# A change to a kernel

A Trainium2 kernel in raw Bass. Each change is traced through the code before it is run; then its result is given, and at the end why.

## The inputs

From the reference program:

~~~python
kernel_name = 'mk_vit_tower_cls_d1_tok_img4096_r4_efc593'
~~~

The reference program's inputs, by name, type and shape:

~~~text
x: float32 [64, 128, 64, 2]
cls_tok: float32 [1, 1, 1024]
L0_tok_log_dt: float32 [128]
L0_tok_B: float32 [128, 64, 2]
L0_tok_inv_A_real: float32 [128, 64]
L0_tok_A_imag: float32 [128, 64]
L0_attn_w_down: float32 [128, 1024]
L0_attn_b_down: float32 [128]
L0_attn_w_up: float32 [1024, 128]
L0_attn_b_up: float32 [1024]
L0_attn_gate1: float32 []
L0_attn_hy_in_w: float32 [552, 128]
L0_attn_hy_conv_w: float32 [288, 1, 7]
L0_attn_hy_conv_b: float32 [288]
L0_attn_hy_dt_bias: float32 [4]
L0_attn_hy_A_log: float32 [4]
L0_attn_hy_D: float32 [4]
L0_attn_hy_fcD_w: float32 [4, 256]
L0_attn_hy_norm_w: float32 [256]
L0_attn_hy_out_w: float32 [128, 256]
L0_ffn_base_W: float32 [1024, 1024]
L0_ffn_base_b: float32 [1024]
L0_ffn_router_W: float32 [15, 1024]
L0_ffn_router_b: float32 [15]
L0_ffn_A: float32 [8, 16, 1024]
L0_ffn_B: float32 [8, 1024, 16]
L0_ffn_expert_map: int32 [15]
~~~

## The kernel

This version passes the check below. Parts that the changes do not touch are left out, as marked.

~~~python
from contextlib import ExitStack
import numpy as np
import concourse.bass as bass
from concourse import mybir
F32 = mybir.dt.float32
F32R = mybir.dt.float32r
I32 = mybir.dt.int32
ALU = mybir.AluOpType
ACT = mybir.ActivationFunctionType
AX = mybir.AxisListType
P = 128
PI = float(np.pi)
EPS = 1e-5
ROUND = float(1.5 * 2 ** 23)
# ... lines 15 to 17 left out
class Step:
    def __init__(self, sem, per, unit=1):
        self.sem, self.per, self.unit = sem, per, unit
    def after(self, eng, n, j=None):
        if isinstance(n, int) and n < 0:
            return
        j = self.per if j is None else j
        eng.wait_ge(self.sem, (n * self.per + j) * self.unit)
def build(nc, x, cls_tok, log_dt, tok_B, inv_A_real, A_imag, w_down, b_down, w_up, b_up, gate1, in_w,
          conv_w, conv_b, dt_bias, A_log, hy_D, fcD_w, norm_w, out_w, base_W, base_b, router_W, router_b,
          lora_A, lora_B, expert_map, out, pairs=64):
    CS, NHT, NST, _ = x.shape
    DM, HID = w_down.shape
    KC = HID // P
# ... lines 32 to 36 left out
    NE, RK, _ = lora_A.shape
    NR = router_W.shape[0]
    FW = HID + P + NR + 1
    HALF = HID // 2
    OB = 3 * P
# ... lines 42 to 48 stand in the diff
        def sb(name, shape, dt=F32, ctx=None):
            return (ctx or keep).enter_context(nc.sbuf_tensor(name, shape, dt))
        def sem(name):
            return keep.enter_context(nc.semaphore(name))
        w_hi = sb("w_hi", [P, KC, FW], F32R)
        w_lo = sb("w_lo", [P, KC, FW], F32R)
        wdT = sb("wdT", [P, KC, DM])
        wu_hi = sb("wu_hi", [P, HID], F32R)
        wu_lo = sb("wu_lo", [P, HID], F32R)
        lb_hi = sb("lb_hi", [P, HID], F32R)
        lb_lo = sb("lb_lo", [P, HID], F32R)
# ... lines 60 to 63 left out
        owT = sb("owT", [P, 2, DM])
        ident = sb("ident", [P, P])
        earlier = sb("earlier", [P, P], F32R)
# ... lines 67 to 75 stand in the diff
        negA = sb("negA", [P, NH])
        Dbc = sb("Dbc", [P, NH])
        bdn = sb("bdn", [P, 1])
# ... lines 79 to 85 left out
        TP, TQ, TJR, TJI = slice(0, 16), slice(16, 32), slice(32, 48), slice(51, 67)
        TSR, TSI, NTAB = slice(48, 51), slice(67, 70), 70
        TCOS, TSIN = slice(32, 51), slice(51, 70)
        tables = nc.dram_tensor("tables", (NHT // 2, P, 2, NTAB), F32, kind="Internal").ap()
        T = sb("T", [P, 2, HID])
        HB = sb("HB", [P, 2, HID])
        Mt = sb("Mt", [P, 2 * NH, CS])
# ... lines 93 to 98 stand in the diff
                return sb(name, shape, dt, tmp)
            stage = [T[:, 0, :], T[:, 1, :], HB[:, 0, :], HB[:, 1, :], ts("st4", [P, HID])[:, :], ts("st5", [P, HID])[:, :]]
            NS = len(stage)
            inw_s = ts("inw_s", [P, 4, P])
            bc_s = ts("bc_s", [P, P])
            dt_s = ts("dt_s", [2 * NH, P])
            fc_s = ts("fc_s", [NH, DIN])
            ow_s = ts("ow_s", [P, DIN])
            nw = ts("nw", [P, 2])
            alog = ts("alog", [P, NH])
            gate = ts("gate", [P, 1])
            gt0 = ts("gt0", [P, 1])
            emap = ts("emap", [P, NR], I32)
            emf = ts("emf", [P, NR])
# ... lines 113 to 119 stand in the diff
            ai_s = ts("ai_s", [P, NST])
            ar_s = ts("ar_s", [P, NST])
            b_s = ts("b_s", [P, NST, 2])
            dup = ts("dup", [P, 4, NST, 2])
            par = ts("par", [P, 4, NHT])
            ldt = ts("ldt", [P, NHT])
            lst = ts("lst", [P, 35])
            lsp = ts("lsp", [P, 35])
# ... lines 128 to 139 stand in the diff
            vim = Mt[:, :, :].rearrange("p a b -> p (a b)").rearrange("p (c h n) -> p c h n", c=2, h=HCH)
            px, py = (dup[:, 2 * k:2 * k + 2].rearrange("p a n r -> p (a n r)").rearrange("p (h n) -> p h n", h=HCH)
                      for k in range(2))
            pieces = [("w", o) for o in range(5)] + [("b", 0)] + [("w", o) for o in range(5, KC)] + \
                     [("A", 0), ("r", 0), ("d", 0), ("u", 0)]
            def tsem(name):
                return tmp.enter_context(nc.semaphore(name))
            s_ld = [tsem(f"s_ld{i}") for i in range(NS)]
            s_small, s_wt, s_hi, s_lo = tsem("s_small"), tsem("s_wt"), tsem("s_hi"), tsem("s_lo")
# ... lines 149 to 161 stand in the diff
                loaded.append(count[n % NS])
            jobs = [([inw_s[:, 2, :], inw_s[:, 3, :]], P, wx[:, :].rearrange("p (a b) -> p a b", a=2), None, 1.0, -1),
                    ([inw_s[:, 0, :], inw_s[:, 1, :]], P, wz[:, :].rearrange("p (a b) -> p a b", a=2), None, 1.0, -1),
# ... lines 165 to 169 left out
            for n, (kind, o) in enumerate(pieces):
                rows = NR if kind == "r" else P
                for g in range(2):
                    ks = slice(4 * g, 4 * g + 4)
                    src = [stage[n % NS][0:rows, (4 * g + k) * P:(4 * g + k + 1) * P] for k in range(4)]
                    if kind in "wAr":
                        at = {"w": PLACE[o % KC] * P, "A": HID, "r": HID + P}[kind]
                        jobs.append((src, rows, w_hi[:, ks, at:at + rows], w_lo[:, ks, at:at + rows], 1.0, n))
                    elif kind == "d":
                        jobs.append((src, rows, wdT[:, ks, :], None, 1.0, n))
                    else:
                        hi, lo = (wu_hi, wu_lo) if kind == "u" else (lb_hi, lb_lo)
                        hi, lo = (w[:, 512 * g:512 * g + 512].rearrange("p (a b) -> p a b", a=4) for w in (hi, lo))
                        jobs.append((src, rows, hi, lo, al1[:, 0:1] if kind == "u" else 1.0, n))
# ... lines 184 to 190 stand in the diff
                def small(dst, src):
                    sp.dma_start(dst, src).then_inc(s_small, 16)
                sp.dma_start(ldt[:, :], log_dt.unsqueeze(0).broadcast_to([P, NHT])).then_inc(s_first, 16)
                sp.dma_start(ai_s[:, :], A_imag).then_inc(s_first, 16)
                sp.dma_start(ar_s[:, :], inv_A_real).then_inc(s_first, 16)
                sp.dma_start(b_s[:, :, :], tok_B).then_inc(s_first, 16)
                small(inw_s[:, :, :], in_w[0:4 * P, :].rearrange("(a p) d -> p a d", p=P))
                small(dt_s[:, :], in_w[2 * DIN + 2 * DST:2 * DIN + 2 * DST + 2 * NH, :])
                small(fc_s[:, :], fcD_w)
                small(ow_s[:, :], out_w)
                small(nw[:, 0:1], norm_w[0:P].unsqueeze(1))
                small(nw[:, 1:2], norm_w[P:DIN].unsqueeze(1))
                cwr = conv_w.rearrange("c a k -> c (a k)")
# ... lines 204 to 211 stand in the diff
                small(alog[:, :], A_log.unsqueeze(0).broadcast_to([P, NH]))
# ... lines 213 to 218 stand in the diff
                    small(cwb[32 * k:32 * k + DST, :], cwr[DIN + DST * k:DIN + DST * (k + 1), :])
                    small(cbb[32 * k:32 * k + DST, :], conv_b[DIN + DST * k:DIN + DST * (k + 1)].unsqueeze(1))
                for c in range(CHUNKS):
                    sp.wait_ge(s_tab, 2 * c + 2)
# ... lines 223 to 228 stand in the diff
            def _(pool):
                pool.memset(bc_s[:, :], 0.0).then_inc(s_zero, 1)
                pool.memset(cwb[:, :], 0.0).then_inc(s_zero, 1)
# ... lines 232 to 239 left out
                for b in range(2):
                    r = slice(CS * b, CS * (b + 1))
                    pool.wait_ge(s_masks, 1 + 4 * b)
                    for dst, cols, sign in ((earlier0, r, 1), (later0, r, -1), (m_gt, slice(0, CS), 1),
                                            (m_lt, slice(0, CS), -1)):
                        pool.affine_select(out=dst[r, cols], in_=ones[r, 0:CS], compare_op=ALU.is_gt, fill=0.0,
# ... lines 246 to 248 left out
                                   base=0, pattern=[[-2, NST]], channel_multiplier=1).then_inc(s_consts, 1)
                pool.iota(lst_i[:, 0:16], pattern=[[1, 16]], base=0, channel_multiplier=0).then_inc(s_consts, 1)
                pool.iota(lst_i[:, 16:32], pattern=[[16, 16]], base=0, channel_multiplier=0).then_inc(s_consts, 1)
# ... lines 252 to 264 stand in the diff
                pool.memset(U[:, :, :, :], 0.0)
                links = [0]
                def link(ins):
                    links[0] += 1
                    ins.then_inc(s_chain, 1)
                    pool.wait_ge(s_chain, links[0])
                TT = pool.tensor_tensor
                pool.memset(w_hi[:, :, FW - 1:FW].bitcast(F32), 0.0)
                pool.memset(w_lo[:, :, FW - 1:FW].bitcast(F32), 0.0)
                pool.wait_ge(s_small, 16 * NSMALL)
                link(pool.tensor_copy(emf[:, :], emap[:, :]))
# ... lines 276 to 285 stand in the diff
                    al, be = (v[n][:, hs].unsqueeze(2).broadcast_to([P, HCH, 16]) for n in ("al", "be"))
                    Vr, Vi, to = vre[:, c % 2], vim[:, c % 2], tab[:, c % 2]
                    pool.wait_ge(s_vals, 4 * c + 2)
                    if c > 1:
                        pool.wait_ge(s_kept[c % 2], 16 * (c // 2))
                    TT(to[:, :, TP], Vr, al, ALU.mult)
                    TT(px, Vi, be, ALU.mult)
                    TT(to[:, :, TQ], Vr, be, ALU.mult)
                    link(TT(py, Vi, al, ALU.mult))
                    TT(to[:, :, TP], to[:, :, TP], px, ALU.add).then_inc(s_tab, 1)
                    TT(to[:, :, TQ], to[:, :, TQ], py, ALU.subtract).then_inc(s_tab, 1)
                    pool.wait_ge(s_tab, 2 * c + 2)
            @block.tensor
            def _(pe):
# ... lines 300 to 305 left out
                pe.wait_ge(s_small, 16 * NSMALL)
                for k, (src, m, _, lo, _, n) in enumerate(jobs):
                    if n >= 0:
                        pe.wait_ge(s_ld[n % NS], loaded[n])
# ... lines 310 to 313 left out
                    for c, a in enumerate(src):
# ... lines 315 to 317 left out
            def _(act):
# ... lines 319 to 322 left out
                def load(n):
                    kind, o = pieces[n]
                    st = stage[n % NS]
# ... lines 326 to 335 stand in the diff
                        dst = st.rearrange("p (a d) -> p a d", a=KC)
                    act.dma_start(dst, dram[kind](o)).then_inc(s_ld[n % NS], 16)
                for n in range(NS):
                    load(n)
                act.wait_ge(s_first, 64)
                act.activation(v["t0"][:, :], ldt[:, :], ACT.Tanh, scale=1.0 / 16).then_inc(s_tdt, 1)
                act.wait_ge(s_par, 1)
                act.activation(v["t1"][:, :], banks[7][:, P:2 * P], ACT.Exp).then_inc(s_exps, 1)
                act.wait_ge(s_sg, 1)
                act.activation(v["t0"][:, :], v["sg"][:, :], ACT.Tanh, scale=0.5).then_inc(s_trig, 1)
                act.wait_ge(s_om, 1)
                act.activation(v["t2"][:, :], v["om"][:, :], ACT.Sin).then_inc(s_trig, 1)
                act.activation(v["t3"][:, :], v["om"][:, :], ACT.Sin, scale=0.5).then_inc(s_trig, 1)
                act.wait_ge(s_masks, 9)
                act.activation(earlier[:, :], earlier0[:, :], ACT.Copy)
                act.activation(later[:, :], later0[:, :], ACT.Copy)
                nxt, k = NS, 0
                def evacuate(k, nxt):
                    src, m, dst, lo, scale, n = jobs[k]
                    act.wait_ge(s_wt, k + 1)
                    if n >= 0 and pieces[n][0] == "u":
                        act.wait_ge(s_gate, 1)
                    cols = banks[k % RING][:, 0:len(src) * m].rearrange("p (a b) -> p a b", b=m)
                    act.activation(dst, cols, ACT.Copy, scale=scale).then_inc(s_hi, 1)
                    if n >= 0 and last_job[n] == k and nxt < len(pieces):
# ... lines 361 to 363 left out
                def waves(c):
# ... lines 365 to 367 left out
                    act.activation(sinv[:, c % 2], frac[:, c % 2], ACT.Sin, scale=-TURN).then_inc(s_sin, 1)
                    act.activation(cosv[:, c % 2], absf[:, c % 2], ACT.Sin, scale=-TURN,
# ... lines 370 to 376 left out
                for c in range(CHUNKS):
                    if c % 2 == 0:
                        waves(c)
                        falls(c)
                    else:
                        falls(c)
# ... lines 383 to 393 stand in the diff
                    for _ in range(PER_CHUNK):
                        nxt = evacuate(k, nxt)
                        k += 1
# ... lines 397 to 400 left out
            def _(dve):
                cnt = [0]
                def link(ins):
                    cnt[0] += 1
                    ins.then_inc(s_dve, 1)
                    dve.wait_ge(s_dve, cnt[0])
                TT, TS, STT = dve.tensor_tensor, dve.tensor_scalar, dve.scalar_tensor_tensor
                V = {n: t[:, :] for n, t in v.items()}
                dve.wait_ge(s_consts, 6)
# ... lines 410 to 415 stand in the diff
                dve.wait_ge(s_first, 64)
                for k, src in enumerate((ai_s[:, :], ar_s[:, :], b_s[:, :, 0], b_s[:, :, 1])):
                    dve.tensor_copy(dup[:, k, :, :], src.unsqueeze(2).broadcast_to([P, NST, 2])).then_inc(s_dup, 1)
                dve.wait_ge(s_tdt, 1)
                link(TS(V["t2"], V["t0"], -1.0, 1.0, ALU.mult, ALU.add))
                link(dve.reciprocal(V["t3"], V["t2"]))
                link(STT(V["dt"], V["t0"], 1.0, V["t3"], ALU.add, ALU.mult))
# ... lines 423 to 426 left out
                link(TS(V["ar"], V["t1"], -1.0, None, ALU.mult))
                TT(V["sg"], V["ar"], V["dt"], ALU.mult).then_inc(s_sg, 1)
                def reduce(arg, k, r):
# ... lines 430 to 432 left out
                    link(TS(k, arg, 0.5 / PI, ROUND, ALU.mult, ALU.add))
                    link(TS(k, k, ROUND, None, ALU.subtract))
                    link(STT(r, k, -c1, arg, ALU.mult, ALU.add))
                    link(STT(r, k, -c2, r, ALU.mult, ALU.add))
                    link(STT(r, k, -c3, r, ALU.mult, ALU.add))
                    return TS(r, r, 3.1415925, -3.1415925, ALU.min, ALU.max)
                ai, br, bi = par[:, 0, :], par[:, 2, :], par[:, 3, :]
                link(TT(V["t4"], ai, V["dt"], ALU.mult))
                reduce(V["t4"], V["er"], V["om"]).then_inc(s_om, 1)
                dve.wait_ge(s_om, 1)
                link(TS(omt[:, :], V["om"], 0.5 / PI, None, ALU.mult))
                def phases(c):
                    hs, b = slice(c * HCH, (c + 1) * HCH), c % 2
                    every = [P, HCH, NL]
                    if c > 1:
                        dve.wait_ge(s_exp, c - 1)
                        dve.wait_ge(s_sin, 2 * (c - 1))
                    link(TT(turns[:, :, :], lsp[:, :].unsqueeze(1).broadcast_to(every),
# ... lines 451 to 458 stand in the diff
                    dve.wait_ge(s_sin, 2 * c + 2)
                    dve.wait_ge(s_exp, c + 1)
# ... lines 461 to 464 left out
                    if c > 1:
                        dve.wait_ge(s_kept[c % 2], 16 * (c // 2))
                    TT(tab[:, b, :, TCOS], cosv[:, b, :, 16:35], decay[:, b, :, 16:35], ALU.mult).then_inc(s_vals, 1)
                    TT(tab[:, b, :, TSIN], sinv[:, b, :, 16:35], decay[:, b, :, 16:35], ALU.mult).then_inc(s_vals, 1)
# ... lines 469 to 507 stand in the diff
                        if lo is None or k < nlo[0]:
                            continue
# ... lines 510 to 515 left out
                        if scale == 1.0:
                            TT(lo, cols, dst.bitcast(F32), ALU.subtract).then_inc(s_lo, 1)
                        else:
                            STT(lo, cols, scale, dst.bitcast(F32), ALU.mult, ALU.subtract).then_inc(s_lo, 1)
                for c in range(CHUNKS):
                    if c + 1 < CHUNKS:
# ... lines 522 to 524 left out
                    if c == 0:
                        dve.wait_ge(s_exps, 3)
                        link(TS(negA[:, :], alog[:, :], -1.0, None, ALU.mult))
                        link(TS(gate[:, :], gt0[:, :], 1.0, None, ALU.add))
                        link(dve.reciprocal(al1[:, :], gate[:, :]))
                        link(TS(be1[:, :], al1[:, :], -1.0, 1.0, ALU.mult, ALU.add))
                        link(TS(al1[:, :], al1[:, :], 1.0, None, ALU.add))
                        link(dve.reciprocal(gate[:, :], al1[:, :]))
                        TT(be1[:, :], be1[:, :], gate[:, :], ALU.mult).then_inc(s_gate, 1)
                second_parts(1000)
        T2 = sb("T2", [P, HID])
        XM = sb("XM", [P, P])
# ... lines 537 to 544 stand in the diff
        WI = sb("WI", [P, 2, 3, CS])
        VB = sb("VB", [P, 2, 16, 16])
        V2 = sb("V2", [P, 2, 16, 16])
# ... lines 548 to 583 left out
        XHI = sb("XHI", [P, 2, KC, P], F32R)
        XLO = sb("XLO", [P, 2, KC, P], F32R)
# ... lines 586 to 592 left out
        PW = sb("PW", [P, NE, NR])
        WE = sb("WE", [P, NE])
# ... lines 595 to 602 left out
        per = dict(cls_in=(1, 16), xswap=1, xt=1, xtc=2, wr=1, wi=1, wsum=1, v1=1, v2=1, vsum=1,
                   km=2, hev=4, st1=4, rs1=1, sd1=1, nm1=1, xh1=1, tt=1, tr1=2, xte=2, down=1, gelu=1,
                   pin=3, conv0=4, conv=NCONV, cbm=TAPS - 1, cbc=TAPS - 1, dtc=NDT, asp=2, edt=1, xs=3, sz=1, trx=1, gram=1, xse=1,
                   rf=2, rb=2, seg=1, ex=1, g4=2, dd=1, nf=1, nb=1, ns=1, mm=1, xd=1, yy=1, y1=1, yz=1, sq=2,
                   ms=1, rs=1, yn=2, tyn=1, yte=1, outp=1, u2=1, gt=1, gth=1, gtl=1,
                   fetched=(2, 16), upb=(1, 16), baseb=(1, 16), up=2, h1=2, st2=4, rs2=1, nm2=1, xh2=1, tr2=2, xhi=2, xlo=2,
                   rt=1, sm=NSM, se=1, hw=1, trh=1, hwe=1, hwl=1, o=2, part=1, fin=2)
        S = {}
# ... lines 611 to 617 stand in the diff
            eng.wait_ge(x_in[p], (i - p) * 24 + 48)
        def wait_carry(eng, t, p):
            if not (isinstance(t, int) and t < 0):
                eng.wait_ge(carry[p], (t - p) * 16 + 32)
        def wait_stored(eng, t, p):
            if not (isinstance(t, int) and t < 0):
                eng.wait_ge(stored[p], (t - p) * 16 + 32)
        def inc(ins, name):
            ins.then_inc(S[name].sem, S[name].unit)
        def wait(eng, n, **at):
            for name, j in at.items():
                S[name].after(eng, n, j)
        def apart(eng):
            eng.nop(nofuse=True)
        def active(i, lag, count):
            return (not isinstance(i, int)) or 0 <= i - lag < count
# ... lines 634 to 638 left out
        LOOP_FROM, LOOP_TO, LAST = 8, CLS - 2, TILES + 5
        assert CLS % 2 == 0 and LOOP_TO > LOOP_FROM
# ... lines 641 to 646 left out
            for i in range(LOOP_TO, LAST):
                body(i, i % 2)
        with nc.Block() as block:
# ... lines 650 to 658 stand in the diff
                        wait_carry(sp, i - 2, p)
                        sp.dma_start(T[:, p, :], cls_tok[0].broadcast_to([P, HID])).then_inc(S["cls_in"].sem, 16)
                    if active(i, 5, TILES):
                        store(i - 5, 1 - p)
                    if active(i, 3, TILES):
                        src = at(carried, i - 3)
                        wait(sp, i - 3, upb=1)
                        wait(sp, i - 4, tr2=2)
                        apart(sp)
                        wait(sp, i - 4, gt=1)
                        apart(sp)
                        inc(sp.dma_start(T2[:, :], src[:, 0:HID]), "fetched")
                        inc(sp.dma_start(XM[:, :], src[:, HID:HID + P]), "fetched")
                    if active(i, 0, TILES):
                        dst = at(carried, i)
                        wait(sp, i, gelu=1)
                        apart(sp)
                        sp.dma_start(dst[:, HID:HID + P], U[:, p, 0, :]).then_inc(carry[p], 16)
                        wait(sp, i, tt=1)
                        apart(sp)
                        sp.dma_start(dst[:, 0:HID], T[:, p, :]).then_inc(carry[p], 16)
                def at(dram, t):
                    return dram[t] if isinstance(t, int) else dram[bass.ds(t, 1)].rearrange("a f k -> (a f) k")
                def load_x(t, p):
                    wait(sp, t - 2, xt=1, xswap=1, v1=1, wr=1, v2=1, wi=1)
                    apart(sp)
                    tb = tables[t] if isinstance(t, int) else tables[bass.ds(t, 1)].rearrange("a f b k -> (a f) b k")
                    sp.dma_start(TB[:, p, :, :], tb).then_inc(x_in[p], 16)
                    for b in range(2):
                        h = t * 2 + b
                        src = x[:, h, :, :].rearrange("c n r -> c (n r)") if isinstance(t, int) \
                            else x[:, bass.ds(h, 1), :, :].rearrange("c a n r -> c (a n r)")
                        sp.dma_start(XI[CS * b:CS * (b + 1), p, :], src).then_inc(x_in[p], 16)
                def store(t, p):
                    wait(sp, t, fin=2)
                    apart(sp)
                    if isinstance(t, int) and t == CLS:
                        sp.dma_start(out[:, 0, :], HB[0:CS, p, :]).then_inc(stored[p], 16)
                        return
                    for b in range(2):
                        row = t * 2 + b + 1
                        dst = out[:, row, :] if isinstance(t, int) else out[:, bass.ds(row, 1), :].rearrange("c a d -> c (a d)")
                        sp.dma_start(dst, HB[CS * b:CS * (b + 1), p, :]).then_inc(stored[p], 16)
                iterations(sp, body)
                sp.wait_ge(stored[0], 16 * (CLS + 1))
                sp.wait_ge(stored[1], 16 * CLS)
            @block.gpsimd
            def _(pool):
                def body(i, p):
                    A, A1, D, E = active(i, 0, CLS), active(i, 0, TILES), active(i, 4, TILES), active(i, 5, TILES)
                    B = active(i, 2, TILES)
                    H, G = active(i, 1, TILES + 2), active(i, 2, TILES + 2)
                    q, r, td, te = i - 1, i - 2, i - 4, i - 5
                    def swap():
                        if A:
# ... lines 714 to 716 left out
                            xi = XI[:, p, :].rearrange("p (n r) -> p n r", r=2)
                            inc(pool.tensor_copy(XSW[:, :, :], xi[:, :, ::-1]), "xswap")
                    def kernel_q():
                        if A:
                            wait_x(pool, i, p)
                            wait(pool, i - 1, vsum=1)
                            inc(pool.tensor_tensor(V2[:, :, :, :], TB[:, p, :, TQ].unsqueeze(2).broadcast_to([P, 2, 16, 16]),
                                                   TB[:, p, :, TJI].unsqueeze(3).broadcast_to([P, 2, 16, 16]), ALU.mult), "v2")
                    def shift_imag():
                        if A:
                            wait(pool, i, xtc=2)
                            wait(pool, i - 1, wsum=1)
                            inc(pool.tensor_tensor(WI[:, :, :, :], XTC[:, :, :].unsqueeze(2).broadcast_to([P, 2, 3, CS]),
                                                   TB[:, p, :, TSI].unsqueeze(3).broadcast_to([P, 2, 3, CS]), ALU.mult), "wi")
                    def gram_back():
                        if G:
                            wait(pool, r, g4=2)
# ... lines 734 to 776 left out
                    def bias_up():
                        if B:
# ... lines 779 to 782 left out
                            row = carried[t] if isinstance(t, int) else carried[bass.ds(t, 1)].rearrange("a f k -> (a f) k")
                            inc(pool.dma_start(row[:, 0:HID], b_up.unsqueeze(0).broadcast_to([P, HID]),
                                               accum_op=ALU.add), "upb")
                    def bias_base():
                        if E:
# ... lines 788 to 790 left out
                            inc(pool.dma_start(HB[:, 1 - p, :], base_b.unsqueeze(0).broadcast_to([P, HID]),
# ... lines 792 to 833 left out
            def _(act):
                def copy(dst, src, name, scale=1.0):
                    inc(act.activation(dst, src, ACT.Copy, scale=scale), name)
                def body(i, p):
                    A, A1 = active(i, 0, CLS), active(i, 0, TILES)
                    D, E = active(i, 4, TILES), active(i, 5, TILES)
                    H, G = active(i, 1, TILES + 2), active(i, 2, TILES + 2)
# ... lines 841 to 867 left out
                    def norm_y(a):
                        if G:
                            wait(act, r, rs=1)
                            ya = v3(XD[:, :, :].rearrange("p a b -> p (a b)"), 256)[:, a, :]
                            inc(act.activation(ya, ya, ACT.Copy, scale=RS[:, a:a + 1]), "yn")
# ... lines 873 to 957 left out
                    def silu_bc(k):
                        if H:
                            wait(act, q, cbc=TAPS - 1)
                            wait(act, r, gram=1)
                            n = slice(32 * k, 32 * k + DST)
# ... lines 963 to 1014 left out
            def _(dve):
                TT, TS, STT = dve.tensor_tensor, dve.tensor_scalar, dve.scalar_tensor_tensor
                def body(i, p):
                    A, A1 = active(i, 0, CLS), active(i, 0, TILES)
                    D, E = active(i, 4, TILES), active(i, 5, TILES)
                    H, G = active(i, 1, TILES + 2), active(i, 2, TILES + 2)
                    q, r, td, te = i - 1, i - 2, i - 4, i - 5
                    xd = XD[:, :, :].rearrange("p a b -> p (a b)")
                    def conv(s, c):
                        if H:
# ... lines 1025 to 1030 left out
                            inc(STT(CX[:, c, :, s:CS], src[:, :, 0:CS - s], cw[:, c, k:k + 1], CX[:, c, :, s:CS],
                                    ALU.mult, ALU.add), "conv")
                    def softplus(j):
# ... lines 1034 to 1043 left out
                        elif j == 1:
                            wait(dve, q - 1, edt=1)
                            ins = STT(f["a"], f["x"], -1.0, f["x"], ALU.mult, ALU.min)
                        elif j == 2:
                            wait(dve, q, edt=1)
                            ins = TS(f["z"], f["u"], 2.0, None, ALU.add)
                        elif j == 3:
                            ins = dve.reciprocal(f["w"], f["z"])
# ... lines 1052 to 1055 left out
                        elif j == 6:
                            ins = TS(f["p"], f["w"], LOG1P[4], None, ALU.mult)
                        elif j < 10:
                            ins = STT(f["p"], f["p"], LOG1P[10 - j], f["w"], ALU.add, ALU.mult)
                        elif j == 10:
                            ins = STT(f["p"], f["p"], LOG1P[0], f["z"], ALU.add, ALU.mult)
                        elif j == 11:
                            wait(dve, q - 1, nb=1)
                            ins = STT(f["dt"], f["x"], 0.0, f["p"], ALU.max, ALU.add)
# ... lines 1065 to 1068 left out
                    def kernel_p():
                        if A:
                            wait_x(dve, i, p)
                            wait(dve, i - 1, km=2)
                            inc(TT(VB[:, :, :, :], TB[:, p, :, TP].unsqueeze(2).broadcast_to([P, 2, 16, 16]),
                                   TB[:, p, :, TJR].unsqueeze(3).broadcast_to([P, 2, 16, 16]), ALU.mult), "v1")
# ... lines 1075 to 1078 left out
                    def shift_real():
                        if A:
                            wait(dve, i, xtc=1)
                            wait(dve, i - 1, km=2)
                            inc(TT(W[:, :, 1:4, :], W[:, :, 0, :].unsqueeze(2).broadcast_to([P, 2, 3, CS]),
                                   TB[:, p, :, TSR].unsqueeze(3).broadcast_to([P, 2, 3, CS]), ALU.mult), "wr")
# ... lines 1085 to 1088 left out
                    def gram(d):
                        if G:
# ... lines 1091 to 1099 left out
                            inc(ins, "g4")
# ... lines 1101 to 1106 left out
                    def gram_forth():
                        if G:
                            wait(dve, r, g4=2)
# ... lines 1110 to 1130 left out
                    def mean_square():
                        if G:
                            wait(dve, r, sq=2)
                            wait(dve, r - 1, rs=1)
                            inc(TS(MS[:, :], SSQ[:, :], 1.0 / DIN, EPS, ALU.mult, ALU.add), "ms")
                    def gated_lo():
                        if D:
                            wait(dve, td, gth=1)
                            inc(TT(GTS[:, 1, :], GT[:, :], GTS[:, 0, :].bitcast(F32), ALU.subtract), "gtl")
                    def weighted_lo():
                        if E:
                            wait(dve, te, hwe=1)
                            inc(STT(HWS[:, 1, :], bR[:, 0:P], 2.0, HWS[:, 0, :].bitcast(F32), ALU.mult, ALU.subtract), "hwl")
                    def router(j):
# ... lines 1145 to 1155 left out
                        elif j == 2:
                            wait(dve, te, se=1)
                            inc(dve.reciprocal(RE[:, :], SE[:, :]), "sm")
# ... lines 1159 to 1164 left out
                        elif j == 5:
                            inc(TT(PQ[:, :], EL[:, :], PQ[:, :], ALU.subtract), "sm")
                        elif j == 6:
                            inc(TT(PW[:, :, :], onehot[:, :, :], PQ[:, :].unsqueeze(1).broadcast_to([P, NE, NR]),
# ... lines 1169 to 1171 left out
                        elif j == 8:
                            wait(dve, te - 1, trh=1)
                            inc(STT(HW[:, :].rearrange("p (e r) -> p e r", e=NE), bR[:, REST:REST + P].rearrange("p (e r) -> p e r", e=NE),
                                    RE[:, 0:1], WE[:, :].unsqueeze(2).broadcast_to([P, NE, RK]), ALU.mult, ALU.mult), "hw")
                    def stats_1(j):
                        if not A1:
                            return
                        if j < 2:
                            if isinstance(i, int) and i == CLS:
                                dve.wait_ge(S["cls_in"].sem, 16)
# ... lines 1182 to 1189 left out
                        else:
                            wait(dve, i, st1=3)
                            inc(TS(VE1[:, :], MV1[:, 1:2], EPS, None, ALU.add), "st1")
                    def gated_b():
                        if D:
# ... lines 1195 to 1197 left out
                            inc(STT(GT[:, :], bY[:, P:2 * P], be1[:, 0:1], XM[:, :], ALU.mult, ALU.add), "gt")
                    def residual(h):
                        if D:
                            wait(dve, td, up=h + 1, fetched=2)
                            wait_stored(dve, td - 2, p)
                            c = slice(HALF * h, HALF * (h + 1))
                            inc(TT(HB[:, p, c], bT[:, :], T2[:, c], ALU.add), "h1")
                    def stats_2(j):
# ... lines 1206 to 1215 left out
                        else:
                            wait(dve, td, st2=3)
                            inc(TS(VE2[:, :], MV2[:, 1:2], EPS, None, ALU.add), "st2")
                    def split_lo(g):
                        if D:
                            wait(dve, td, xhi=g + 1)
                            wait(dve, td - 2, o=2)
                            ks = slice(4 * g, 4 * g + 4)
                            inc(TT(XLO[:, p, ks, :], v3(bT[:, :], P), XHI[:, p, ks, :].bitcast(F32), ALU.subtract), "xlo")
# ... lines 1225 to 1230 left out
                    def split_decays(part):
                        if H:
# ... lines 1233 to 1236 left out
                            else:
                                wait(dve, q, asp=1)
                                inc(TT(AS[:, 1], SP16["aa"][:, :, :, :], AS[:, 0].bitcast(F32), ALU.subtract), "asp")
# ... lines 1240 to 1320 left out
            def _(pe):
                mm, tr = pe.matmul, pe.transpose
                def body(i, p):
# ... lines 1324 to 1391 left out
                    def bT_free(user):
                        if user == TURN_D:
                            wait(pe, min(i, CLS) if isinstance(i, int) else i, xte=2)
# ... lines 1395 to 1399 left out
                        else:
                            wait(pe, td - 1, xlo=2)
                            wait(pe, min(i - 1, CLS) if isinstance(i, int) else i - 1, xte=2)
# ... lines 1403 to 1434 left out
                    def project_bc():
                        if H:
                            wait(pe, min(q, TILES - 1) if isinstance(i, int) else q, gelu=1)
# ... lines 1438 to 1450 left out
                    def u_ready():
                        wait(pe, min(q, TILES - 1) if isinstance(i, int) else q, gelu=1)
# ... lines 1453 to 1503 left out
                    def project_out():
                        if G:
                            wait(pe, r, yte=1, g4=2, dd=1)
# ... lines 1507 to 1580 left out
~~~

## The check

Each version is built for the chip and then run in the instruction-level simulator with its race detector on. The run must end, and the outputs must be finite and agree with the reference within bounds. A version can fail by a data race, a semaphore race, a deadlock, NaN or inf, wrong values, a read of memory that it has not written, or a refusal by the build. The simulator fills memory that was never written with NaN and refuses most reads of bytes that still belong to an earlier tile.

## Change 1, to the kernel above

~~~diff
--- before.py
+++ after.py
@@ -42,7 +42,6 @@
     REST = 2 * P
     PLACE = (0, 1, 2, 6, 3, 4, 5, 7)
     BCP = 48
-    BIAS_ROWS, BIAS_LO = 64, 32
     TILES = pairs + 1
     CLS = pairs
     with ExitStack() as keep:
@@ -67,9 +66,6 @@
         later = sb("later", [P, P], F32R)
         m_lt = sb("m_lt", [P, CS])
         m_gt = sb("m_gt", [P, CS])
-        row_sel = sb("row_sel", [P, P], F32R)
-        up_bias = sb("up_bias", [P, HID], F32R)
-        base_bias = sb("base_bias", [P, HID], F32R)
         rbias = sb("rbias", [P, NR])
         onehot = sb("onehot", [P, NE, NR])
         dtb = sb("dtb", [P, NH])
@@ -93,6 +89,10 @@
         GF = sb("GF", [P, 2, CS])
         GB = sb("GB", [P, 2, CS])
         U = sb("U", [P, 2, 2, P])
+        XI = sb("XI", [P, 2, P])
+        TB = sb("TB", [P, 2, 2, NTAB])
+        x_in = [sem("x_in_even"), sem("x_in_odd")]
+        s_kept = [sem(f"s_kept{i}") for i in range(2)]
         banks = [keep.enter_context(nc.psum_tensor(f"bank{i}", [P, 512], F32)) for i in range(8)]
         with ExitStack() as tmp:
             def ts(name, shape, dt=F32):
@@ -113,7 +113,6 @@
             half_pi = ts("half_pi", [P, 1])
             omt = ts("omt", [P, NHT])
             ones = ts("ones", [P, P])
-            bias_s = ts("bias_s", [BIAS_ROWS, 2, HID])
             earlier0 = ts("earlier0", [P, P])
             later0 = ts("later0", [P, P])
             evm = ts("evm", [P, NST])
@@ -128,12 +127,12 @@
             lst_i = ts("lst_i", [P, 35], I32)
             v = {n: ts("v_" + n, [P, NHT]) for n in
                  ("dt", "ar", "sg", "om", "t0", "t1", "t2", "t3", "t4", "er", "ei", "co", "Gr", "Gi", "al", "be")}
-            evc = ts("evc", [P, 1])
-            odc = ts("odc", [P, 1])
+            evc, evc2, evc2m = (ts(n, [P, 1]) for n in ("evc", "evc2", "evc2m"))
+            odc, odcm2 = ts("odc", [P, 1]), ts("odcm2", [P, 1])
             sgn = ts("sgn", [P, 1])
             HCH = 16
             tab = ts("tab", [P, 2, HCH, NTAB])
-            turns, near = ts("turns", [P, HCH, 35]), ts("near", [P, HCH, 35])
+            turns = ts("turns", [P, HCH, 35])
             frac, absf, rate = (ts(n, [P, 2, HCH, 35]) for n in ("frac", "absf", "rate"))
             cosv, sinv, decay = (ts(n, [P, 2, HCH, 35]) for n in ("cosv", "sinv", "decay"))
             vre = ts("vre", [P, 2, HCH, 16])
@@ -149,13 +148,11 @@
             s_first, s_tables, s_onehot = tsem("s_first"), tsem("s_tables"), tsem("s_onehot")
             s_pool, s_dve, s_act = tsem("s_pool"), tsem("s_dve"), tsem("s_act")
             s_zero, s_masks, s_consts = tsem("s_zero"), tsem("s_masks"), tsem("s_consts")
-            s_bias, s_sel = tsem("s_bias"), tsem("s_sel")
             s_dup, s_par, s_tdt, s_exps = tsem("s_dup"), tsem("s_par"), tsem("s_tdt"), tsem("s_exps")
             s_sg, s_om, s_trig = tsem("s_sg"), tsem("s_om"), tsem("s_trig")
             s_albe, s_tab, s_vals, s_chain = tsem("s_albe"), tsem("s_tab"), tsem("s_vals"), tsem("s_chain")
             s_gate = tsem("s_gate")
             s_red, s_dec, s_sin, s_exp = tsem("s_red"), tsem("s_dec"), tsem("s_sin"), tsem("s_exp")
-            s_kept = [tsem(f"s_kept{i}") for i in range(2)]
             loaded, count = [], [0] * NS
             for n, (kind, _) in enumerate(pieces):
                 count[n % NS] += 16 * (NE if kind == "b" else 1)
@@ -184,7 +181,7 @@
             splits = np.cumsum([j[3] is not None for j in jobs]).tolist()
             last_job = {j[5]: k for k, j in enumerate(jobs)}
             RING, SMALL_JOBS, PER_CHUNK = 4, 7, 3
-            NSMALL, CHUNKS = 25, NHT // HCH
+            NSMALL, CHUNKS = 23, NHT // HCH
             block = tmp.enter_context(nc.Block())
             @block.sync
             def _(sp):
@@ -204,8 +201,6 @@
                 for c in range(2):
                     small(cw[:, c, :], cwr[c * P:(c + 1) * P, :])
                     small(cb[:, c:c + 1], conv_b[c * P:(c + 1) * P].unsqueeze(1))
-                small(bias_s[:, 0, :], b_up.unsqueeze(0).broadcast_to([BIAS_ROWS, HID]))
-                small(bias_s[:, 1, :], base_b.unsqueeze(0).broadcast_to([BIAS_ROWS, HID]))
                 small(rbias[:, :], router_b.unsqueeze(0).broadcast_to([P, NR]))
                 small(emap[:, :], expert_map.unsqueeze(0).broadcast_to([P, NR]))
                 small(dtb[:, :], dt_bias.unsqueeze(0).broadcast_to([P, NH]))
@@ -213,6 +208,10 @@
                 small(Dbc[:, :], hy_D.unsqueeze(0).broadcast_to([P, NH]))
                 small(bdn[:, :], b_down.unsqueeze(1))
                 small(gate[:, :], gate1.broadcast_to([P, 1]))
+                n = pieces.index(("b", 0))
+                st4 = stage[n].rearrange("p (a e r) -> p a e r", a=KC, e=NE)
+                for e in range(NE):
+                    sp.dma_start(st4[:, :, e, :], lora_B[e].rearrange("(a p) r -> p a r", p=P)).then_inc(s_ld[n], 16)
                 sp.wait_ge(s_zero, 3)
                 for k in range(2):
                     small(bc_s[32 * k:32 * k + DST, :], in_w[2 * DIN + DST * k:2 * DIN + DST * (k + 1), :])
@@ -223,6 +222,13 @@
                     sp.wait_ge(s_vals, 4 * c + 4)
                     sp.dma_start(tables[c * HCH // 2:(c + 1) * HCH // 2].rearrange("t f b k -> f t b k"),
                                  tab[:, c % 2, :, :].rearrange("f (t b) k -> f t b k", b=2)).then_inc(s_kept[c % 2], 16)
+                    if c == 1:
+                        sp.wait_ge(s_kept[0], 16)
+                        for t in range(2):
+                            sp.dma_start(TB[:, t, :, :], tables[t]).then_inc(x_in[t], 16)
+                            for b in range(2):
+                                sp.dma_start(XI[CS * b:CS * (b + 1), t, :],
+                                             x[:, 2 * t + b, :, :].rearrange("c n r -> c (n r)")).then_inc(x_in[t], 16)
                 for k in range(2):
                     sp.wait_ge(s_kept[k], 16 * CHUNKS // 2)
             @block.gpsimd
@@ -252,13 +258,6 @@
                 for k, s in enumerate((512, 256, 768)):
                     pool.iota(lst_i[:, 32 + k:33 + k], pattern=[[1, 1]], base=s,
                               channel_multiplier=0).then_inc(s_consts, 1)
-                pool.memset(row_sel[:, :].bitcast(F32), 0.0).then_inc(s_sel, 1)
-                pool.memset(up_bias[:, :].bitcast(F32), 0.0).then_inc(s_sel, 1)
-                pool.memset(base_bias[:, :].bitcast(F32), 0.0).then_inc(s_sel, 1)
-                pool.wait_ge(s_sel, 3)
-                for k, row in enumerate((0, BIAS_LO)):
-                    pool.memset(row_sel[row:row + 1, :].bitcast(F32), 1.0).then_inc(s_sel, 1)
-                    pool.wait_ge(s_sel, 4 + k)
                 pool.memset(half_neg[:, :], -0.5)
                 pool.memset(GF[:, :, :], 0.0)
                 pool.memset(GB[:, :, :], 0.0)
@@ -276,10 +275,6 @@
                 for e in range(NE):
                     pool.tensor_scalar(onehot[:, e, :], emf[:, :], float(e), None, ALU.is_equal).then_inc(s_onehot, 1)
                 pool.wait_ge(s_onehot, NE)
-                pool.wait_ge(s_bias, 2)
-                for k, dst in enumerate((up_bias, base_bias)):
-                    lo = slice(BIAS_LO, BIAS_ROWS)
-                    link(TT(dst[lo, :], bias_s[lo, k, :], dst[lo, :].bitcast(F32), ALU.subtract))
                 pool.wait_ge(s_albe, 1)
                 for c in range(CHUNKS):
                     hs = slice(c * HCH, (c + 1) * HCH)
@@ -326,10 +321,6 @@
                     if n >= NS:
                         act.wait_ge(s_wt, last_job[n - NS] + 1)
                     if kind == "b":
-                        st4 = st.rearrange("p (a e r) -> p a e r", a=KC, e=NE)
-                        for e in range(NE):
-                            act.dma_start(st4[:, :, e, :],
-                                          lora_B[e].rearrange("(a p) r -> p a r", p=P)).then_inc(s_ld[n % NS], 16)
                         return
                     dst = st[0:NR, :] if kind == "r" else st
                     if kind == "u":
@@ -383,11 +374,8 @@
                         waves(c)
                     if c == 0:
                         act.wait_ge(s_small, 16 * NSMALL)
-                        act.wait_ge(s_sel, 3)
                         act.activation(alog[:, :], alog[:, :], ACT.Exp).then_inc(s_exps, 1)
                         act.activation(gt0[:, :], gate[:, :], ACT.Exp, scale=-1.0).then_inc(s_exps, 1)
-                        act.activation(up_bias[0:BIAS_ROWS, :], bias_s[:, 0, :], ACT.Copy).then_inc(s_bias, 1)
-                        act.activation(base_bias[0:BIAS_ROWS, :], bias_s[:, 1, :], ACT.Copy).then_inc(s_bias, 1)
                         while k < SMALL_JOBS:
                             nxt = evacuate(k, nxt)
                             k += 1
@@ -410,6 +398,9 @@
                 link(dve.tensor_copy(lst[:, :], lst_i[:, :]))
                 link(dve.tensor_reduce(evc[:, :], evm[:, :], AX.X, ALU.add))
                 link(TS(odc[:, :], evc[:, :], -1.0, 1.0, ALU.mult, ALU.add))
+                TS(evc2[:, :], evc[:, :], 2.0, None, ALU.mult)
+                TS(evc2m[:, :], evc[:, :], -2.0, None, ALU.mult)
+                TS(odcm2[:, :], odc[:, :], -2.0, None, ALU.mult)
                 link(TT(sgn[:, :], odc[:, :], evc[:, :], ALU.subtract))
                 dve.tensor_copy(lsp[:, 0:32], lst[:, 0:32])
                 link(TS(lsp[:, 32:35], lst[:, 32:35], sgn[:, 0:1], None, ALU.mult))
@@ -451,8 +442,9 @@
                             omt[:, hs].unsqueeze(2).broadcast_to(every), ALU.mult))
                     TT(rate[:, b], lst[:, :].unsqueeze(1).broadcast_to(every),
                        V["sg"][:, hs].unsqueeze(2).broadcast_to(every), ALU.mult).then_inc(s_dec, 1)
-                    link(TS(near[:, :, :], turns[:, :, :], ROUND, None, ALU.add))
-                    link(STT(frac[:, b], near[:, :, :], ROUND, turns[:, :, :], ALU.subtract, ALU.subtract))
+                    near = absf[:, b]
+                    link(TS(near, turns[:, :, :], ROUND, None, ALU.add))
+                    link(STT(frac[:, b], near, ROUND, turns[:, :, :], ALU.subtract, ALU.subtract))
                     STT(absf[:, b], frac[:, b], -1.0, frac[:, b], ALU.mult, ALU.max).then_inc(s_red, 1)
                 def values(c):
                     b = c % 2
@@ -469,39 +461,61 @@
                 NL = 35
                 phases(0)
                 dve.wait_ge(s_trig, 3)
-                link(TS(V["t1"], V["t0"], -1.0, 1.0, ALU.mult, ALU.add))
-                link(dve.reciprocal(V["co"], V["t1"]))
-                link(STT(V["t0"], V["t0"], 2.0, V["co"], ALU.mult, ALU.mult))
-                link(TT(V["t3"], V["t3"], V["t3"], ALU.mult))
-                link(TS(V["t3"], V["t3"], -2.0, None, ALU.mult))
-                link(TS(V["co"], V["t3"], 1.0, None, ALU.add))
-                link(TT(V["er"], V["t0"], V["co"], ALU.mult))
-                link(TT(V["er"], V["er"], V["t3"], ALU.add))
-                link(STT(V["ei"], V["t0"], 1.0, V["t2"], ALU.add, ALU.mult))
-                link(TT(V["t1"], V["ar"], V["ar"], ALU.mult))
-                link(TT(V["t0"], ai, ai, ALU.mult))
-                link(TT(V["t1"], V["t1"], V["t0"], ALU.add))
-                link(dve.reciprocal(V["t0"], V["t1"]))
-                link(TT(V["t1"], V["er"], V["ar"], ALU.mult))
-                link(TT(V["t2"], V["ei"], ai, ALU.mult))
-                link(TT(V["t1"], V["t1"], V["t2"], ALU.add))
-                link(TT(V["t2"], V["ei"], V["ar"], ALU.mult))
-                link(TT(V["t3"], V["er"], ai, ALU.mult))
-                link(TT(V["t2"], V["t2"], V["t3"], ALU.subtract))
-                link(TT(V["t1"], V["t1"], V["t0"], ALU.mult))
-                link(TT(V["t2"], V["t2"], V["t0"], ALU.mult))
-                link(TT(V["t0"], bi, V["t2"], ALU.mult))
-                link(TT(V["Gr"], br, V["t1"], ALU.mult))
-                link(TT(V["Gr"], V["Gr"], V["t0"], ALU.subtract))
-                link(TT(V["t0"], bi, V["t1"], ALU.mult))
-                link(TT(V["Gi"], br, V["t2"], ALU.mult))
-                link(TT(V["Gi"], V["Gi"], V["t0"], ALU.add))
-                link(TS(V["t0"], V["Gi"], odc[:, 0:1], -2.0, ALU.mult, ALU.mult))
-                link(TS(V["al"], V["Gr"], evc[:, 0:1], 2.0, ALU.mult, ALU.mult))
-                link(TT(V["al"], V["al"], V["t0"], ALU.add))
-                link(TS(V["t0"], V["Gi"], evc[:, 0:1], -2.0, ALU.mult, ALU.mult))
-                link(TS(V["be"], V["Gr"], odc[:, 0:1], -2.0, ALU.mult, ALU.mult))
-                TT(V["be"], V["be"], V["t0"], ALU.add).then_inc(s_albe, 1)
+                at = {}
+                def put(name, ins):
+                    cnt[0] += 1
+                    ins.then_inc(s_dve, 1)
+                    at[name] = cnt[0]
+                def after(*names):
+                    dve.wait_ge(s_dve, max(at[n] for n in names))
+                put("den", TS(V["t1"], V["t0"], -1.0, 1.0, ALU.mult, ALU.add))
+                put("s2", TT(V["t4"], V["t3"], V["t3"], ALU.mult))
+                after("den")
+                put("rden", dve.reciprocal(V["co"], V["t1"]))
+                put("ar2", TT(V["Gr"], V["ar"], V["ar"], ALU.mult))
+                put("ai2", TT(V["Gi"], ai, ai, ALU.mult))
+                after("rden")
+                put("em1", STT(V["dt"], V["t0"], 2.0, V["co"], ALU.mult, ALU.mult))
+                after("ai2")
+                put("n2", TT(V["Gr"], V["Gr"], V["Gi"], ALU.add))
+                put("cosi", TS(V["t1"], V["t4"], -2.0, 1.0, ALU.mult, ALU.add))
+                after("n2")
+                put("rn2", dve.reciprocal(V["t3"], V["Gr"]))
+                put("ei", STT(V["ei"], V["dt"], 1.0, V["t2"], ALU.add, ALU.mult))
+                after("cosi")
+                put("er0", TT(V["er"], V["dt"], V["t1"], ALU.mult))
+                after("rn2")
+                put("brr", TT(V["co"], br, V["t3"], ALU.mult))
+                after("er0")
+                put("er", STT(V["er"], V["t4"], -2.0, V["er"], ALU.mult, ALU.add))
+                put("bir", TT(V["al"], bi, V["t3"], ALU.mult))
+                put("eiai", TT(V["t1"], V["ei"], ai, ALU.mult))
+                put("eiar", TT(V["t2"], V["ei"], V["ar"], ALU.mult))
+                after("er")
+                put("erar", TT(V["t0"], V["er"], V["ar"], ALU.mult))
+                put("erai", TT(V["be"], V["er"], ai, ALU.mult))
+                after("erar")
+                put("qr", TT(V["t0"], V["t0"], V["t1"], ALU.add))
+                after("erai")
+                put("qi", TT(V["t2"], V["t2"], V["be"], ALU.subtract))
+                after("qr")
+                put("g1", TT(V["Gr"], V["co"], V["t0"], ALU.mult))
+                after("qi")
+                put("g2", TT(V["Gi"], V["al"], V["t2"], ALU.mult))
+                put("g3", TT(V["t1"], V["co"], V["t2"], ALU.mult))
+                put("g4", TT(V["t3"], V["al"], V["t0"], ALU.mult))
+                after("g2")
+                put("Gr", TT(V["Gr"], V["Gr"], V["Gi"], ALU.subtract))
+                after("g4")
+                put("Gi", TT(V["t1"], V["t1"], V["t3"], ALU.add))
+                after("Gr")
+                put("al0", TS(V["al"], V["Gr"], evc2[:, 0:1], None, ALU.mult))
+                put("be0", TS(V["be"], V["Gr"], odcm2[:, 0:1], None, ALU.mult))
+                after("al0", "Gi")
+                put("al", STT(V["al"], V["t1"], odcm2[:, 0:1], V["al"], ALU.mult, ALU.add))
+                after("be0")
+                STT(V["be"], V["t1"], evc2m[:, 0:1], V["be"], ALU.mult, ALU.add).then_inc(s_albe, 1)
+                after("al")
                 nlo = [0]
                 def second_parts(n):
                     for k, (src, m, dst, lo, scale, _) in enumerate(jobs):
@@ -537,8 +551,6 @@
         carried = nc.dram_tensor("carried", (TILES, P, HID + P), F32, kind="Internal").ap()
         H0 = sb("H0", [P, HID])
         XHT = sb("XHT", [P, KC, P])
-        XI = sb("XI", [P, 2, P])
-        TB = sb("TB", [P, 2, 2, NTAB])
         XSW = sb("XSW", [P, NST, 2])
         XTC = sb("XTC", [P, 2, CS])
         W = sb("W", [P, 2, 4, CS])
@@ -611,7 +623,6 @@
         for n, c in per.items():
             c, unit = c if isinstance(c, tuple) else (c, 1)
             S[n] = Step(sem(n), c, unit)
-        x_in = [sem("x_in_even"), sem("x_in_odd")]
         stored = [sem("stored_even"), sem("stored_odd")]
         carry = [sem("carry_even"), sem("carry_odd")]
         def wait_x(eng, i, p):
@@ -650,9 +661,7 @@
             @block.sync
             def _(sp):
                 def body(i, p):
-                    if isinstance(i, int) and i == 0:
-                        load_x(0, 0)
-                    if active(i, -1, CLS + 1) and not (isinstance(i, int) and i + 1 >= CLS):
+                    if active(i, -1, CLS + 1) and not (isinstance(i, int) and not 1 < i + 1 < CLS):
                         load_x(i + 1, 1 - p)
                     if isinstance(i, int) and i == CLS:
                         wait(sp, i - 2, xh1=1)
~~~

### Trace

1. The hunks, in order.
   - `BIAS_ROWS, BIAS_LO`, `row_sel`, `up_bias`, `base_bias`, `bias_s`, `s_bias` and `s_sel` go, with their memsets, copies, subtracts and two `small` loads. `NSMALL` drops from 25 to 23.
   - `XI`, `TB` and `x_in` are created before `tmp`. `s_kept` moves to `keep`.
   - `evc2`, `evc2m` and `odcm2` are new [P, 1] columns. `near` becomes a view of `absf[:, b]`.
   - The lora_B loads move from the ACT queue to the SP queue.
   - SP at `c == 1` fills `TB` and `XI` for tiles 0 and 1.
   - The long DVE chain is rewritten with `put`/`after`.
   - The main block no longer loads tiles 0 and 1.

2. Removed bias buffers. In the printed main block, `bias_up` and `bias_base` add `b_up` and `base_b` by accumulating DMA, so no printed line reads `row_sel`, `up_bias` or `base_bias`. Left-out lines cannot be checked. Exactly two `small` calls leave, and 25 - 2 = 23, so every `16 * NSMALL` wait is still met exactly.

3. Waits that leave with them. ACT loses `s_sel >= 3`; the next two activations read `alog` and `gate`, covered by `s_small`. Pool loses `s_sel` and `s_bias`, which ordered only the removed tiles; what follows waits on `s_albe`. `s_exps` still reaches 3 (`t1`, `alog`, `gt0`), as DVE expects.

4. Space. Setup gains `XI` 1024 B, `TB` 2240 B and three columns. It loses 512 + 4096 + 4096 B of kept tiles, 8192 B of `bias_s` and 2240 B of `near`. The main phase loses 8704 B. Growth is negative, so nothing new has to fit.

5. `near = absf[:, b]`. Can it overwrite an `absf` that ACT still reads? For c = 0 and 1 each half is fresh. For c = 2, `dve.wait_ge(s_sin, 2 * (c - 1))` asks for 2, the sine and cosine of chunk 0, the last reader of half 0. At c = 7 it asks for 12, covering chunks 0 to 5; half 1 was last read in chunk 5. Within a chunk, `near` is linked, the `frac` op that reads it is linked, and only then is `absf` written. The reuse is ordered.

6. New columns. `evc` and `odc` are linked before the three TS ops. Those carry no increment, but the following linked `sgn` does, and VectorE is strict FIFO in the Trainium skill's "TensorE: Matmul & The Clock Gate" page. `lsp[:, 0:32]` followed by a linked `lsp[:, 32:35]` has the same form. Many linked ops follow before the first read, so the stale pointer-scalar hazard of back-to-back VectorE ops does not arise.

7. lora_B on SP. `pieces.index(("b", 0))` is 5, so the target is `stage[5]` = `st5`, whose first use this is (5 < NS = 6). `s_ld[5]` receives 16·NE, equal to `loaded[5]`. ACT's `load(5)` now returns early. Piece 11 uses the same slot, and its load first waits on `s_wt` for `last_job[5] + 1`; that transpose follows PE's wait on `loaded[5]`. So the two queues' increments cannot mix.

8. DVE chain, first half. Numbers are relative `s_dve` counts.
   - 1 den→t1, 2 s2→t4; wait 1; 3 rden→co, 4 ar2→Gr, 5 ai2→Gi; wait 3; 6 em1→dt.
   - Wait 5; 7 n2→Gr, 8 cosi→t1. t4 came from 2, and t1's old reader is 3.
   - Wait 7; 9 rn2→t3, 10 ei→ei. dt came from 6.
   - Wait 8; 11 er0. Wait 9; 12 brr→co, whose old reader is 6.
   - Wait 11; 13 er, 14 bir→al, 15 eiai→t1, 16 eiar→t2. ei came from 10; the old readers of t1 and t2 are 11 and 10.
   Each value read and each buffer overwritten lies at or below the preceding wait.

9. DVE chain, second half.
   - Wait 13; 17 erar→t0, 18 erai→be. Wait 17; 19 qr reads 17 and 15. Wait 18; 20 qi reads 16 and 18.
   - Wait 19; 21 g1→Gr. Wait 20; 22 g2→Gi, 23 g3→t1 (old reader 19), 24 g4→t3.
   - Wait 22; 25 Gr. Wait 24; 26 Gi, held in t1. Wait 25; 27 al0→al (old readers 22 and 24), 28 be0→be (old reader 20).
   - Wait 27; 29 al reads 26 and 27. Wait 28; 30 be reads 26 and 28.
   Does any live value get lost in `dt` or `t4`? `phases` uses `omt` and `sg`, and the printed later readers want only `al` and `be`. Lines 461 to 464 are unseen.

10. Algebra. em1 = 2t/(1-t) with t = tanh(sg/2), which is e^sg - 1. cosi = 1 - 2s². er = em1·cos - 2s² and ei = e^sg·sin, as in the old chain. Gr = (br·qr - bi·qi)/n2 and Gi = (br·qi + bi·qr)/n2. al = 2·ev·Gr - 2·od·Gi and be = -2·od·Gr - 2·ev·Gi. Only rounding changes.

11. Is `al` (29) ordered for Pool, when only 30 raises `s_albe`? Op 30 is issued behind 29 on the strict FIFO VectorE, where the next op does not start until the pipe empties. The increment is attached to the later op on that engine, so it follows 29. The trailing `after("al")` concerns DVE alone.

12. Prefetch source. NHT = 128, HCH = 16, so CHUNKS = 8 and chunk 0 writes `tables[0:8]`. Before reading `tables[0]` and `tables[1]`, SP runs `sp.wait_ge(s_kept[0], 16)`. At that point only chunk 0 has incremented `s_kept[0]` (chunk 2 comes later in SP's order), so 16 means all of chunk 0 landed. Chunk 1's store, perhaps in flight, goes to `tables[8:16]`. The wait depends only on an issued DMA, so it cannot hang.

13. Prefetch counts. Each `x_in[t]` gets 16 + 2·16 = 48. `wait_x` asks 48 for i = 0 (p = 0) and i = 1 (p = 1), and 96 for i = 2. SP has no wait for these DMAs at the end of setup. Could the destination be reused? No: `TB`, `XI` and `x_in` belong to `keep`, so leaving `tmp` frees none of them.

14. Main loads. At i = 0, i + 1 = 1 fails `1 < i + 1` and is skipped. At i = 1, tile 2 loads into slot 0 after `wait(sp, 0, xt=1, xswap=1, ...)`, whose producers had needed the 48. The runtime loop over 8 to 61 loads tiles 9 to 62. At i = 62, tile 63 loads; at i = 63, 64 < 64 fails. Tiles 0 and 1 come once from setup and 2 to 63 once from here. Other chunks' stores finish under SP's final `s_kept` waits of 64.

15. Weighing. No fault was found. The riskiest new access is the read of `tables[0:2]` into `TB` while setup is still storing tables; `sp.wait_ge(s_kept[0], 16)` closes it for the source, and `wait_x`'s 48 for the readers. Residual doubt rests on left-out lines and on DMAs that may span the two blocks. The forecast is that the version passes.

Verdict before the run: it passes the check (chance of passing: 87 in 100).

### Result

The version passed the check.

## Why change 1 passed

A near version failed with a data race:

~~~text
RaceCondition: Single-core race (core 0)
READ(v_t3) without proper synchronization with prior op WRITE(v_t3) which is DVE instruction #44, but this READ is only synchronized with DVE instructions through #43.
Prior Instruction I-684 : DVE Reciprocal wait:S[s_dve]>=30 out=[dt.float32@v_t3_set:[[128, 128], [1, 128]]] in=[dt.float32@v_Gr_set:[[128, 128], [1, 128]]]  update:S[s_dve]++1
Current Instruction I-688 : DVE TensorTensor out=[dt.float32@v_co_set:[[128, 128], [1, 128]]] in=[dt.float32@par_set+256:[[512, 128], [1, 128]], dt.float32@v_t3_set:[[128, 128], [1, 128]]] op=AluOpType.mult  update:S[s_dve]++1
  Fil
~~~

From that version to this one:

~~~diff
--- before.py
+++ after.py
@@ -485,4 +485,5 @@
                 after("cosi")
                 put("er0", TT(V["er"], V["dt"], V["t1"], ALU.mult))
+                after("rn2")
                 put("brr", TT(V["co"], br, V["t3"], ALU.mult))
                 after("er0")
@@ -491,4 +492,5 @@
                 put("eiai", TT(V["t1"], V["ei"], ai, ALU.mult))
                 put("eiar", TT(V["t2"], V["ei"], V["ar"], ALU.mult))
+                after("er")
                 put("erar", TT(V["t0"], V["er"], V["ar"], ALU.mult))
                 put("erai", TT(V["be"], V["er"], ai, ALU.mult))
~~~

The chain most easily breaks where a `put` reads a result above the last count waited for. Counted within the rewritten chain, `rn2` is 9 and `cosi` is 8. `brr` reads `V["t3"]`, which `rn2` writes, and `after("rn2")` stands directly before it.

The near version lacks that line, so the last wait before `brr` is `after("cosi")`. The message matches: I-684, the Reciprocal writing `v_t3`, is DVE instruction #44, while the read by I-688 is synchronized only through #43. I-688 multiplies a slice of `par` by `v_t3` into `v_co`, which is `brr`. The intervening `ei` and `er0` do not satisfy the checker.

The second added line, `after("er")`, does the same for `erar`: otherwise the wait stands at `er0`, 11, while `er` is 13. That pair is not in the message and was not run alone.

The message shows the rule: a same-engine read on VectorE must be synchronized through its writer's instruction, here by a wait that reaches its writer's count or by an explicit drain. The Vector engine page of the Trainium skill also says that a same-engine read-after-write is not safe by issue order alone. It found one intervening operation enough in the cases measured, so harm from the near version on a chip is not shown.

The trace in hindsight. The forecast was right. Steps 8 and 9 decided it: "Wait 9; 12 brr→co" and "Wait 13; 17 erar→t0" are the two places where the near version differs.

Step 4 is false in "`TB` 2240 B": 2·2·70·4 is 1120 B. The total still shrinks.

Step 9's "30 be" is not an `s_dve` count, as step 8 announces; that operation increments `s_albe`, and the chain's last `s_dve` count is 29.

Step 11 is false in "the next op does not start until the pipe empties" as an ordering proof: the skill calls this gap no data-visibility fence and says that an operation not held starts earlier. The pass shows only that the checker accepts `s_albe` for `al`.

Steps 2, 9 and 15 name left-out lines. The result settles the prefetch doubts for the simulator.

To carry over. When a fully linked VectorE chain is rewritten with selective waits, number every operation and check that each operand's writer, and each earlier reader and writer of a buffer that is overwritten, is at or below the last count waited for, even with other operations in between.
